# A change to a kernel

A Trainium2 kernel in raw Bass. Each change is traced through the code before it is run; then its result is given, and at the end why.

## The inputs

From the reference program:

~~~python
kernel_name = 'mk_conv_attn_hybrid_d4_conv_nchw128_r4_ca248a'
~~~

The reference program's inputs, by name, type and shape:

~~~text
x: float32 [16, 32, 16, 16]
L0_conv_A: float32 [16, 16]
L0_conv_Bm: float32 [16, 64]
L0_conv_Cm: float32 [64, 16]
L0_conv_D: float32 [64]
L0_conv_W_in: float32 [64, 32]
L0_conv_b_in: float32 [64]
L0_conv_W_out: float32 [32, 64]
L0_conv_b_out: float32 [32]
L0_conv_gamma: float32 [32]
L0_conv_beta: float32 [32]
L1_conv_w1: float32 [16, 32]
L1_conv_b1: float32 [16]
L1_conv_a1: float32 []
L1_conv_w2: float32 [16, 32]
L1_conv_b2: float32 [16]
L1_conv_a2: float32 []
L1_conv_wa: float32 [32, 32]
L1_conv_ba: float32 [32]
L1_conv_aa: float32 []
L2_attn_wq: float32 [32, 32]
L2_attn_wk: float32 [32, 32]
L2_attn_wv: float32 [32, 32]
L2_attn_wo: float32 [32, 32]
L2_attn_lora_A_q: float32 [8, 32]
L2_attn_lora_B_q: float32 [32, 8]
L2_attn_lora_A_k: float32 [8, 32]
L2_attn_lora_B_k: float32 [32, 8]
L2_attn_lora_A_v: float32 [8, 32]
L2_attn_lora_B_v: float32 [32, 8]
L2_ffn_W: float32 [32, 32]
L2_ffn_V: float32 [32, 32]
L2_ffn_gamma: float32 [32]
L2_ffn_beta: float32 [32]
L3_attn_fwd_in_proj: float32 [32, 164]
L3_attn_fwd_conv_w: float32 [96, 4]
L3_attn_fwd_conv_b: float32 [96]
L3_attn_fwd_A_log: float32 [4]
L3_attn_fwd_dt_bias: float32 [4]
L3_attn_fwd_D: float32 [4]
L3_attn_fwd_norm_w: float32 [64]
L3_attn_fwd_out_proj: float32 [64, 32]
L3_attn_bwd_in_proj: float32 [32, 164]
L3_attn_bwd_conv_w: float32 [96, 4]
L3_attn_bwd_conv_b: float32 [96]
L3_attn_bwd_A_log: float32 [4]
L3_attn_bwd_dt_bias: float32 [4]
L3_attn_bwd_D: float32 [4]
L3_attn_bwd_norm_w: float32 [64]
L3_attn_bwd_out_proj: float32 [64, 32]
L3_ffn_ffn_w1: float32 [33, 19, 32, 128]
L3_ffn_ffn_b1: float32 [33, 19, 128]
L3_ffn_ffn_w2: float32 [33, 19, 128, 32]
L3_ffn_ffn_b2: float32 [33, 19, 32]
L3_ffn_wq: float32 [33, 19, 32, 32]
L3_ffn_wk: float32 [33, 19, 32, 32]
L3_ffn_wv: float32 [33, 19, 32, 32]
L3_ffn_wo: float32 [33, 19, 32, 32]
L3_ffn_attn_mask: bool [33, 19]
L3_ffn_ffn_mask: bool [33, 19]
~~~

## The kernel

This version passes the check below. Parts that the changes do not touch are left out, as marked.

~~~python
from contextlib import ExitStack
import numpy as np
import concourse.bass as bass
from concourse import mybir
ALU = mybir.AluOpType
ACT = mybir.ActivationFunctionType
F32 = mybir.dt.float32
BF16 = mybir.dt.bfloat16
U32 = mybir.dt.uint32
I32 = mybir.dt.int32
AX = mybir.AxisListType.X
P = 128
B, C, T = 16, 32, 256
G = P // C
J = B // G
N = J * T
HALF = N // 2
TT = T // P
HEADS = 4
HD = C // HEADS
E2 = 2 * C
NS = 16
PH = E2 // HEADS
K = 4
NB, NOPS, HID = 33, 19, 128
ARENA = 29696
STATES = B * (T + 1)
BANKS = 8
STEP_BANK = HALF // B
assert BANKS * STEP_BANK == T
UNITS = 3 * B
STEPS = (4, 3, 3)
assert np.prod(STEPS) >= NB
EPS = 1e-5
MASKED = -1e30
ROWS = 2 * G * HEADS
WEIGHTS = [
    ("ident", P), ("centre", P), ("avg_by_group", G), ("block", P), ("eps", 1), ("one", 1),
    ("L0_W_in", P), ("L0_BmT", P), ("L0_AT", P), ("L0_Cm", P), ("L0_W_outT", P),
    ("L0_D", 1), ("L0_b_in", 1), ("L0_W_inT", E2), ("L0_beta", 1), ("L0_gamma", 1), ("L0_b_out", 1),
# ... lines 41 to 53 left out
COL = {}
NW = 0
# ... lines 56 to 58 left out
CONSTS = [("identb", P), ("zeros", P), ("mask_above", P), ("mask_below", P), ("zeros2", P)]
CCOL = {}
NC = 0
# ... lines 62 to 64 left out
def hybrid_block(nc, x, weights, consts, w1, b1, w2, b2, wq, wk, wv, wo, attn_mask, ffn_mask, out):
    with ExitStack() as ctx:
        def sb(name, shape, dt=F32):
            return ctx.enter_context(nc.sbuf_tensor(name, shape, dt))
        class Signals(dict):
            def __missing__(self, what):
                self[what] = ctx.enter_context(nc.semaphore("s_" + what.replace(" ", "_")))
                return self[what]
        s = Signals()
        class Chain:
            def __init__(self, eng, sem):
                self.eng, self.sem, self.n = eng, sem, 0
            def __call__(self, ins):
                self.n += 1
                ins.then_inc(self.sem, 1)
                self.eng.wait_ge(self.sem, self.n)
        ps = ctx.enter_context(nc.psum_tensor("ps", [P, 8, HALF], F32))
        wsb = sb("wsb", [P, NW])
        csb = sb("csb", [P, NC], BF16)
        def W(name, rows=P):
            at, w = COL[name]
            return wsb[0:rows, at:at + w]
        def CB(name, rows=P):
            at, w = CCOL[name]
            return csb[0:rows, at:at + w]
        def CB_pair(first, second):
            assert CCOL[first][0] + CCOL[first][1] == CCOL[second][0]
            return csb[:, CCOL[first][0]:CCOL[second][0] + CCOL[second][1]]
        def banks(a, b):
            return ps[:, a:b, :].rearrange("p a b -> p (a b)")
        X = sb("X", [P, N])
        xc = sb("xc", [P, N])
        sq = sb("sq", [P, N])
        sigma = sb("sigma", [P, J * TT * G])
        xn = sb("xn", [P, N])
        u_w = sb("u_w", [P, P])
# ... lines 101 to 107 left out
        mv = sb("mv", [P, J, 2])
        rstd = sb("rstd", [P, J])
        prob = sb("prob", [P, 2, 3 * HALF])
        prob6 = prob[:].rearrange("p a (b c) -> p (a b) c", c=HALF)
        oat = sb("oat", [P, N])
        lora = sb("lora", [P, 3, P])
# ... lines 114 to 118 left out
            def __init__(self):
                self.at = 0
            def __call__(self, *dims):
                n = int(np.prod(dims))
                v = arena[:, self.at:self.at + n]
                self.at += n
                assert self.at <= ARENA - STATES
                names = " ".join("abcd"[:len(dims)])
                if len(dims) == 1:
                    return v
                return v.rearrange(f"p ({names}) -> p {names}", **dict(zip("abcd", dims)))
# ... lines 130 to 144 left out
        fst = sb("fst", [P, 8])
# ... lines 146 to 170 left out
        Xj = X[:].rearrange("p (j t) -> p j t", j=J)
        def halves(t):
            return [t[:, h * HALF:(h + 1) * HALF] for h in range(2)]
        def norm_tensor(pe, n):
            for h in range(2):
                pe.wait_ge(s["X ready"], n + 1)
                nc.tensor.matmul(ps[:, h, :], W("centre"), halves(X)[h], start=True, stop=True).then_inc(s["centred"], 1)
            for h in range(2):
                pe.wait_ge(s["squares"], 2 * n + h + 1)
                for jt in range(h * 4, h * 4 + 4):
                    mm = nc.tensor.matmul(ps[:, 6 + h, jt * G:(jt + 1) * G], sq[:, jt * P:(jt + 1) * P], W("avg_by_group"),
                                          start=True, stop=True)
                mm.then_inc(s["variance"], 1)
            for h in range(2):
                pe.wait_ge(s["1/sigma"], 2 * n + h + 1)
                for jt in range(h * 4, h * 4 + 4):
                    mm = nc.tensor.matmul(ps[:, 2 + h, (jt % 4) * P:(jt % 4 + 1) * P],
                                          sq[:, jt * P:(jt + 1) * P], W("ident"),
                                          start=True, stop=True)
                mm.then_inc(s["1/sigma rows"], 1)
        def norm_vector(dve, n):
            for h in range(2):
                dve.wait_ge(s["squares"], 2 * n + h + 1)
                nc.vector.tensor_copy(halves(xc)[h], ps[:, h, :]).then_inc(s["centred copy"], 1)
            for h in range(2):
                dve.wait_ge(s["sigma"], 2 * n + h + 1)
                cols = sigma[:, h * 4 * G:(h + 1) * 4 * G]
                nc.vector.reciprocal(cols, cols).then_inc(s["1/sigma by token"], 1)
                dve.wait_ge(s["1/sigma by token"], 2 * n + h + 1)
                nc.vector.tensor_copy(halves(sq)[h].rearrange("p (a c) -> p a c", c=C),
                                      cols.unsqueeze(2).to_broadcast([P, 4 * G, C])).then_inc(s["1/sigma"], 1)
            for h in range(2):
                dve.wait_ge(s["1/sigma rows"], 2 * n + h + 1)
                dve.wait_ge(s["centred copy"], 2 * n + h + 1)
                nc.vector.tensor_tensor(halves(xn)[h], halves(xc)[h], ps[:, 2 + h, :], ALU.mult).then_inc(s["normalised"], 1)
        def norm_scalar(act, n):
            act.preload_act_table(ACT.Sqrt)
            for h in range(2):
                act.wait_ge(s["centred"], 2 * n + h + 1)
                nc.scalar.activation(halves(sq)[h], ps[:, h, :], ACT.Square).then_inc(s["squares"], 1)
            for h in range(2):
                act.wait_ge(s["variance"], 2 * n + h + 1)
                cols = slice(h * 4 * G, (h + 1) * 4 * G)
                nc.scalar.activation(sigma[:, cols], ps[:, 6 + h, cols], ACT.Sqrt, bias=W("eps")).then_inc(s["sigma"], 1)
        xnj = xn[:].rearrange("p (j t) -> p j t", j=J)
        def bank_fill(n, k, g, rows, w_in):
            mm = nc.tensor.matmul(ps[0:rows, k, g * P:(g + 1) * P], w_in[:, C * g:C * g + rows],
                                  xnj[:, :, STEP_BANK * k:STEP_BANK * (k + 1)], start=(g == 0), stop=True, skip_group_check=True)
            if g == G - 1:
                mm.then_inc(s["bank filled"], 1)
        def bank_out(k, g, rows, w_out):
            mm = nc.tensor.matmul(ps[C * g:C * g + C, k, 0:P], w_out, states[0:rows, g, :, STEP_BANK * k + 1:STEP_BANK * (k + 1) + 1],
                                  start=True, stop=True)
            if g == G - 1:
                mm.then_inc(s["bank out"], 1)
        def step_columns(k, rows, t):
            return ps[0:rows, k, :].rearrange("p (b t) -> p b t", t=STEP_BANK)[:, :, t]
        def recur_tensor(pe, n, rows, w_in, w_state, w_out):
            for t in range(T):
                k, r = t // STEP_BANK, t % STEP_BANK
                if r == 0 and n == 0:
                    pe.wait_ge(s["bank biased"], k + 1)
                if t > 0:
                    pe.wait_ge(s["state"], n * T + t)
                nc.tensor.matmul(step_columns(k, rows, r), w_state, states[0:rows, :, :, t].rearrange("p g j -> p (g j)"),
                                 start=False, stop=True, skip_group_check=True).then_inc(s["pre-state"], 1)
                if k > 0 and r in (4, 7, 10, 13):
                    bank_out(k - 1, (r - 4) // 3, rows, w_out)
                if k < BANKS - 1 and r in (17, 20, 23, 26):
                    if n == 0 and k + 1 == 6 and r == 17:
                        pe.wait_ge(s["L0 skip added"], 2)
                    if n == 1 and STEP_BANK * (k + 1) == P and r == 17:
                        pe.wait_ge(s["F input"], 2)
                    bank_fill(n, k + 1, (r - 17) // 3, rows, w_in)
            pe.wait_ge(s["state"], (n + 1) * T)
            for g in range(G):
                bank_out(BANKS - 1, g, rows, w_out)
        def recur_scalar(act, n, rows, func):
            for t in range(T):
                act.wait_ge(s["pre-state"], n * T + t + 1)
                nc.scalar.activation(states[0:rows, :, :, t + 1].rearrange("p g j -> p (g j)"),
                                     step_columns(t // STEP_BANK, rows, t % STEP_BANK), func).then_inc(s["state"], 1)
        def add_bank_out(dve, n, k):
            dve.wait_ge(s["bank out"], BANKS * n + k + 1)
            cols = Xj[:, :, STEP_BANK * k:STEP_BANK * (k + 1)]
            return nc.vector.tensor_tensor(cols, cols, ps[:, k, 0:P].rearrange("p (j t) -> p j t", j=J), ALU.add)
        def gate(dve, link, d, j):
            dve.wait_ge(s["M products"], 3 * B * d + 12 * (j + 1))
            link(nc.vector.scalar_tensor_tensor(yg[:, j, :], xf[:, j, :], W(("fwd", "bwd")[d] + "_D"), ps[:, 6 + j % 2, :],
                                                ALU.mult, ALU.add))
            dve.wait_ge(s["M z"], 4 * (d + 1))
            nc.vector.tensor_tensor(yg[:, j, :], yg[:, j, :], zf[:, j, :], ALU.mult).then_inc(s["M y"], 1)
        def decay_part(link, d, part):
            rows, dst = cs[ROWS * d:ROWS * (d + 1), :, :], c3[ROWS * part:ROWS * (part + 1), :, :]
            link(nc.vector.tensor_copy(dst, rows))
            if part < 2:
                link(nc.vector.tensor_tensor(rows, rows, dst, ALU.subtract))
        def decay_operand(d, k):
            sums = c3[:, :, 1 - d:1 - d + T]
            if k < G:
                return nc.vector.tensor_scalar(key_side[d][k // 2][:, k % 2, :].rearrange("p (j t) -> p j t", j=J), sums,
                                               W("key_rows")[:, k:k + 1], W("query_ones")[:, k:k + 1], ALU.mult, ALU.add)
            h = k - G
            return nc.vector.tensor_scalar(query_side[d][:, h, :].rearrange("p (j t) -> p j t", j=J), sums,
                                           W("query_rows")[:, h:h + 1], W("key_minus_ones")[:, h:h + 1], ALU.mult, ALU.add)
# ... lines 276 to 327 left out
        M_BLOCKS = (((0, 0), (0, 1), (1, 1)), ((0, 0), (1, 0), (1, 1)))
        block = ctx.enter_context(nc.Block())
# ... lines 330 to 345 left out
            def attention(i, op, n):
                for m, w in enumerate((wq, wk, wv, wo)):
                    sp.dma_start(w4[:, m, :], w[bass.ds(i, 1), bass.ds(op, 1), :, :].rearrange("a b c d -> (a b) c d")
                                 .to_broadcast([G, C, C])).then_inc(s["R attention weights"], 16)
            def feed_forward(i, op, n, step):
                at = (bass.ds(i, 1), bass.ds(op, 1))
                sp.dma_start(w1s, w1[at[0], at[1], :, :].rearrange("a b c d -> (a b) c d").to_broadcast([G, C, HID]))\
                    .then_inc(s["R first weights"], 16)
                sp.wait_ge(s["R ffn written"], n * 2)
                sp.dma_start(b1s, b1[at[0], at[1], :].rearrange("a b (c d) -> (a b c) d", d=1)).then_inc(s["R ffn weights"], 16)
                sp.dma_start(w2s, w2[at[0], at[1], :, :].rearrange("a b c d -> (a b c) d")).then_inc(s["R ffn weights"], 16)
                sp.dma_start(b2s, b2[at[0], at[1], :].rearrange("a b (c d) -> (a b) c d", d=1).to_broadcast([G, C, 1]))\
                    .then_inc(s["R ffn weights"], 16)
# ... lines 359 to 363 left out
        def _(pe):
# ... lines 365 to 367 left out
            nc.tensor.matmul(ps[0:E2, 5, 0:1], W("L0_W_inT", C), W("L0_beta", C), start=True, stop=True).then_inc(s["L0 folds"], 1)
            pe.wait_ge(s["L0 z bias"], 1)
            nc.tensor.matmul(ps[:, 4, 2 * P:3 * P], W("L0_W_in", E2), d_wout[:], start=True, stop=True)
            nc.tensor.matmul(ps[:, 5, 2:3], W("L0_BmT", E2), z_b[:], start=True, stop=True)
            nc.tensor.matmul(ps[:, 5, 1:2], d_wout[:], z_b[:], start=True, stop=True).then_inc(s["L0 folds"], 1)
            norm_tensor(pe, 0)
            pe.wait_ge(s["L0 weights"], 1)
            pe.wait_ge(s["normalised"], 2)
            for g in range(G):
                bank_fill(0, 0, g, NS, u_w[:])
            for h in range(2):
                nc.tensor.matmul(ps[:, 6 + h, :], g2[:], halves(xn)[h], start=True, stop=True).then_inc(s["L0 skip"], 1)
            recur_tensor(pe, 0, NS, u_w[:], W("L0_AT", NS)[:, 0:NS], g1[0:NS, 0:C])
            pe.wait_ge(s["weights loaded"], 16)
            for i, w in enumerate("qkv"):
                mm = nc.tensor.matmul(ps[:, 0, i * P:(i + 1) * P], W("L2_A_" + w, HD), W(f"L2_B_{w}T", HD), start=True, stop=True)
            mm.then_inc(s["lora products"], 1)
            pe.wait_ge(s["gn done"], 1)
            for i, w in enumerate(("L1_w2T", "L1_w1T", "L1_waT")):
                for h in range(2):
                    nc.tensor.matmul(ps[:, 2 * i + h, :], W(w), halves(xn)[h], start=True, stop=True).then_inc(s["L1 proj"], 1)
            queries = pm[:, 1, :].rearrange("p (j t) -> p j t", j=J)
            pe.wait_ge(s["L1 prelu"], 2)
# ... lines 391 to 444 left out
            for u in range(UNITS + 5):
# ... lines 446 to 488 left out
                if u >= 7 and (u - 7) % 3 == 0:
                    b = (u - 7) // 3
                    pe.wait_ge(s["L2 attended"], b + 1)
                    nc.tensor.matmul(ps[C * (b % G):C * (b % G) + C, 6 + b % 2, T:2 * T], W("L2_wo_by_head"),
                                     oat[:, (b % G) * T:(b % G + 1) * T], start=True, stop=True).then_inc(s["L2 out"], 1)
            norm_tensor(pe, 2)
            pe.wait_ge(s["normalised"], 6)
            for h in range(2):
                nc.tensor.matmul(ps[:, 4 + h, :], W("F_WT"), halves(xn)[h], start=True, stop=True).then_inc(s["F proj"], 1)
            pe.wait_ge(s["F row stats"], 1)
            nc.tensor.matmul(ps[:, 6, 0:2], W("avg_g"), fst[:, 0:2], start=True, stop=True).then_inc(s["F stats"], 1)
            pe.wait_ge(s["F input"], 1)
            for g in range(G):
                bank_fill(1, 0, g, C, W("ident"))
            recur_tensor(pe, 1, C, W("ident"), W("F_VT", C)[:, 0:C], W("ident", C)[:, 0:C])
            norm_tensor(pe, 3)
            pe.wait_ge(s["normalised"], 8)
            for h in range(2):
                mm = nc.tensor.matmul(ps[0:2 * ROWS, 4 + h, :], W("M_dtW"), halves(xn)[h], start=True, stop=True)
            mm.then_inc(s["M dt proj"], 1)
            def project_x(d):
                off = (K - 1) * d
                for gp in range(2):
                    for h in range(2):
                        for gl in range(2):
                            mm = nc.tensor.matmul(ps[E2 * gl:E2 * (gl + 1), 2 * gp + h, :], wx[:, d, :],
                                                  xs[:, 2 * h:2 * h + 2, 2 * gp + gl, off:off + T], start=True, stop=True)
                        mm.then_inc(s["M x proj"], 1)
            def project_z(d):
                for gp in range(2):
                    for h in range(2):
                        nc.tensor.matmul(ps[:, 2 * gp + h, :], W(("fwd", "bwd")[d] + "_z")[:, gp * P:(gp + 1) * P], halves(xn)[h],
                                         start=True, stop=True).then_inc(s["M z proj"], 1)
            def project_out(d):
                pe.wait_ge(s["M squares"], J * (d + 1))
                for bank, lhs, rhs, done in ((4, W("avg_e"), zf, s["M mean squares"]), (6, wout[:, d, :], yg, s["M out"])):
                    for h in range(2):
                        for gp in range(2):
                            mm = nc.tensor.matmul(ps[2 * C * gp:2 * C * (gp + 1), bank + h, :], lhs,
                                                  rhs[:, 2 * h:2 * h + 2, gp * T:(gp + 1) * T], start=True, stop=True)
                        mm.then_inc(done, 1)
# ... lines 530 to 674 left out
            def feed_forward(i, op, n, step):
                for k in range(2 * G):
                    if k >= 4:
                        done = s["R relu scalar"] if k % 2 == 0 else s["R relu vector"]
                        pe.wait_ge(done, n * 4 + (k - 4) // 2 + 1)
                    if k < G:
                        pe.wait_ge(s["R first weights spread"], n * G + (k + 1))
                    nc.tensor.matmul(ps[:, k % 4, :], w1z[:, k % G, :], halves(xn)[k // G], start=True, stop=True)\
                        .then_inc(s["R hidden"], 1)
                    if k in (5, 7):
                        h = (k - 5) // 2
                        pe.wait_ge(s["R ffn weights"], n * 48 + 48)
                        for name in ("R relu scalar", "R relu vector"):
                            pe.wait_ge(s[name], n * 4 + (2 * h + 2))
                        for g in range(G):
                            nc.tensor.matmul(ps[C * g:C * g + C, 4 + h, :], w2s, hidden[:, G * h + g, :], start=True, stop=True)\
                                .then_inc(s["R ffn out"], 1)
            routed("tensor", pe, attention, feed_forward)
        @block.scalar
        def _(act):
            norm_scalar(act, 0)
            act.preload_act_table(ACT.Tanh)
            recur_scalar(act, 0, NS, ACT.Tanh)
            act.wait_ge(s["gn stats"], 1)
            nc.scalar.activation(rstd[:], mv[:, :, 1], ACT.Sqrt, bias=W("eps")).then_inc(s["gn sigma"], 1)
            for i, bias in enumerate(("L1_b2", "L1_b1", "L1_ba")):
                act.wait_ge(s["L1 proj"], 2 * i + 2)
                nc.scalar.activation(pr[:, i, :], ps[:, 2 * i:2 * i + 2, :].rearrange("p a b -> p (a b)"), ACT.Identity,
                                     bias=W(bias)).then_inc(s["L1 biased"], 1)
            act.preload_act_table(ACT.Exp)
            for b in range(B + 2):
                if b < B:
                    act.wait_ge(s["L1 minus max"], b + 1)
# ... lines 708 to 713 left out
                if b == 1:
                    act.wait_ge(s["values turned"], 1)
                    nc.scalar.activation(vt[:].rearrange("p a b -> p (a b)"), banks(6, 8), ACT.Copy).then_inc(s["values by token"], 1)
                if b >= 2:
                    v = b - 2
# ... lines 719 to 724 left out
            def keys_scalar(g):
                for h in range(HEADS):
                    gh = g * HEADS + h
                    ins = nc.scalar.activation(kz[:, gh, :, :].rearrange("p j t -> p (j t)"), qk[:, 1, :], ACT.Copy,
                                               scale=W("head_mask")[:, gh:gh + 1])
                ins.then_inc(s["L2 keys scalar"], 1)
            keys_scalar(0)
            act.wait_ge(s["L2 proj"], 5)
            nc.scalar.activation(vt[:].rearrange("p a b -> p (a b)"), banks(0, 2), ACT.Copy).then_inc(s["L2 values by token"], 1)
            act.preload_act_table(ACT.Exp)
            for u in range(UNITS + 2):
                if u == 1:
                    keys_scalar(2)
# ... lines 738 to 753 left out
                    nc.scalar.activation(prob6[:, v % 6, :], ps[:, 3 + v % 3, :], ACT.Copy).then_inc(s["L2 turned saved"], 1)
            norm_scalar(act, 2)
            act.wait_ge(s["F variance"], 1)
            nc.scalar.activation(fst[:, 3:4], fst[:, 3:4], ACT.Sqrt, bias=W("eps")).then_inc(s["F sigma"], 1)
            act.preload_act_table(ACT.Sigmoid)
            recur_scalar(act, 1, C, ACT.Sigmoid)
            norm_scalar(act, 3)
            rows = 2 * ROWS
            act.wait_ge(s["M dt steps"], 1)
            nc.scalar.activation(drow[0:rows, 1, :], drow[0:rows, 1, :], ACT.Exp).then_inc(s["M dt exp"], 1)
            nc.scalar.activation(fst[0:rows, 4:5], W("M_A_log", rows), ACT.Exp).then_inc(s["M dt exp"], 1)
            act.wait_ge(s["M dt exp"], 1)
            nc.scalar.activation(drow[0:rows, 1, :], drow[0:rows, 1, :], ACT.Ln, bias=W("one", rows)).then_inc(s["M dt log"], 1)
            act.preload_act_table(ACT.Silu)
            def gates(d):
                for k in range(4):
                    gp, h = k // 2, k % 2
                    act.wait_ge(s["M z proj"], 4 * d + k + 1)
                    nc.scalar.activation(zf[:, 2 * h:2 * h + 2, gp * T:(gp + 1) * T],
                                         ps[:, k, :].rearrange("p (j t) -> p j t", j=2), ACT.Silu).then_inc(s["M z"], 1)
            def sigmas(d):
                for h in range(2):
                    act.wait_ge(s["M mean squares"], 2 * d + h + 1)
                    nc.scalar.activation(halves(oat)[h], halves(oat)[h] if d == 0 else ps[:, 4 + h, :], ACT.Sqrt, bias=W("eps"))\
                        .then_inc(s["M sigma"], 1)
            def squares(d, j):
                act.wait_ge(s["M y"], J * d + j + 1)
                nc.scalar.activation(zf[:, j, :], yg[:, j, :], ACT.Square).then_inc(s["M squares"], 1)
            gates(0)
            for d in range(2):
# ... lines 784 to 792 left out
                if d == 0:
                    act.wait_ge(s["M dt turned"], 1)
                    nc.scalar.activation(dtt.rearrange("p a b -> p (a b)"), ps[:, 6, :], ACT.Copy).then_inc(s["M dt by token"], 1)
                if d == 1:
                    for h in range(2):
                        act.wait_ge(s["M mean squares"], h + 1)
                        nc.scalar.activation(halves(oat)[h], ps[:, 4 + h, :], ACT.Copy).then_inc(s["M mean squares saved"], 1)
                act.wait_ge(s["M bc"], 2 * d + 1)
                nc.scalar.activation(bp, banks(4, 6), ACT.Silu, bias=W(name + "_bB")).then_inc(s["M B"], 1)
                act.wait_ge(s["M bc"], 2 * d + 2)
                nc.scalar.activation(cp, banks(6, 8), ACT.Silu, bias=W(name + "_bC")).then_inc(s["M C"], 1)
                if d == 1:
                    gates(1)
                act.preload_act_table(ACT.Exp)
                for n in range(3 * B):
                    count = 3 * B * d + n
                    act.wait_ge(s["M exponent"], count + 1)
                    if count >= 3:
                        act.wait_ge(s["M gram"], count - 2)
                    nc.scalar.activation(decay[:, n % 3, :], ps[:, n % 4, :], ACT.Exp).then_inc(s["M decay"], 1)
                    if n % 12 == 6 and n > 12:
                        squares(d, n // 12 - 1)
                    if d == 1 and n == 2:
                        act.wait_ge(s["M mean squares saved"], 2)
                        sigmas(0)
                        act.preload_act_table(ACT.Exp)
                squares(d, J - 1)
                act.preload_act_table(ACT.Silu if d == 0 else ACT.Sqrt)
            act.wait_ge(s["M forward added"], 1)
            sigmas(1)
            norm_scalar(act, 4)
            def attention(i, op, n):
                for m, dst in enumerate((rq[:, 0, :], rq[:, 1, :], oat[:])):
                    act.wait_ge(s["R proj"], n * 3 + (m + 1))
                    nc.scalar.activation(dst, banks(2 * m, 2 * m + 2), ACT.Copy).then_inc(s["R copied"], 1)
                act.wait_ge(s["R values turned"], n + 1)
                nc.scalar.activation(vt[:].rearrange("p a b -> p (a b)"), banks(6, 8), ACT.Copy).then_inc(s["R values by token"], 1)
                for b in range(B):
                    act.wait_ge(s["R scores T"], n * B + (b + 1))
                    if b >= 2:
                        act.wait_ge(s["R pv"], n * B + (b - 1))
                    nc.scalar.activation(prob[:, b % 2, 0:HALF], ps[:, b % 4, :], ACT.Exp, scale=C ** -0.5).then_inc(s["R exp"], 1)
            def feed_forward(i, op, n, step):
                act.preload_act_table(ACT.Relu)
                act.wait_ge(s["R ffn weights"], n * 48 + 48)
                for k in range(0, 2 * G, 2):
                    act.wait_ge(s["R hidden"], n * 8 + (k + 1))
                    nc.scalar.activation(hidden[:, k, :], ps[:, k % 4, :], ACT.Relu, bias=b1s).then_inc(s["R relu scalar"], 1)
            routed("scalar", act, attention, feed_forward)
        @block.vector
        def _(dve):
# ... lines 844 to 851 left out
            nc.vector.scalar_tensor_tensor(u_w[:], ps[:, 4, 0:P], W("L0_gamma"), W("block"), ALU.mult, ALU.mult)
            nc.vector.tensor_tensor(g1[:], W("block"), ps[:, 4, P:2 * P], ALU.mult).then_inc(s["L0 z bias"], 1)
            dve.wait_ge(s["L0 folds"], 2)
            nc.vector.scalar_tensor_tensor(g2[:], ps[:, 4, 2 * P:3 * P], W("L0_gamma"), W("block"), ALU.mult, ALU.mult)
            nc.vector.tensor_copy(u_b[:], ps[:, 5, 2:3])
            nc.vector.tensor_tensor(o_b[:], W("L0_b_out"), ps[:, 5, 1:2], ALU.add).then_inc(s["L0 weights"], 1)
            norm_vector(dve, 0)
            def bias_bank(k):
                dve.wait_ge(s["bank filled"], k + 1)
                nc.vector.tensor_scalar(ps[0:NS, k, :], ps[0:NS, k, :], u_b[0:NS], None, ALU.add).then_inc(s["bank biased"], 1)
            bias_bank(0)
            for h in range(2):
# ... lines 864 to 886 left out
            for j in range(J):
                ins = nc.vector.bn_aggr(mv[:, j, :], bn6[:, j, :])
            ins.then_inc(s["gn stats"], 1)
            dve.wait_ge(s["lora products"], 1)
            nc.vector.tensor_copy(lora[:].rearrange("p a b -> p (a b)"), ps[:, 0, 0:3 * P])
            dve.wait_ge(s["gn sigma"], 1)
            link(nc.vector.reciprocal(rstd[:], rstd[:]))
            for j in range(J):
                ins = nc.vector.tensor_scalar(xn[:, j * T:(j + 1) * T], Xj[:, j, :], mv[:, j, 0:1], rstd[:, j:j + 1],
                                              ALU.subtract, ALU.mult)
            ins.then_inc(s["gn done"], 1)
            for i, w in enumerate("qkv"):
                link(nc.vector.scalar_tensor_tensor(wqkv[:, i, :], lora[:, i, :], 2.0,
# ... lines 900 to 907 left out
            def prelu(i, slope):
                dve.wait_ge(s["L1 biased"], i + 1)
                link(nc.vector.tensor_scalar(pm[:, i, :], pr[:, i, :], 0.0, W(slope), ALU.min, ALU.mult))
                nc.vector.scalar_tensor_tensor(pm[:, i, :], pr[:, i, :], 0.0, pm[:, i, :], ALU.max, ALU.add)\
                    .then_inc(s["L1 prelu"], 1)
# ... lines 913 to 949 left out
            def keys_vector(g):
                for h in range(HEADS):
                    gh = g * HEADS + h
                    ins = nc.vector.tensor_scalar(kz[:, gh, :, :].rearrange("p j t -> p (j t)"), qk[:, 1, :],
                                                  W("head_mask")[:, gh:gh + 1], None, ALU.mult)
                ins.then_inc(s["L2 keys"], 1)
            for u in range(UNITS + 6):
# ... lines 957 to 976 left out
                if u >= 6 and (u - 6) % 3 == 0 and (u - 6) // 3 < B:
                    b = (u - 6) // 3
                    dve.wait_ge(s["L2 pv"], b + 1)
                    if b >= G:
                        dve.wait_ge(s["L2 out"], b - G + 1)
                    nc.vector.tensor_copy(oat[:, (b % G) * T:(b % G + 1) * T], ps[:, 6 + b % 2, 0:T]).then_inc(s["L2 attended"], 1)
                if u >= 8 and (u - 8) % 3 == 0:
                    b = (u - 8) // 3
                    dve.wait_ge(s["L2 out"], b + 1)
                    rows = X[C * (b % G):C * (b % G) + C, (b // G) * T:(b // G + 1) * T]
                    ins = nc.vector.tensor_tensor(rows, rows, ps[C * (b % G):C * (b % G) + C, 6 + b % 2, T:2 * T], ALU.add)
                    ins.then_inc(s["L2 added"] if b < B - 1 else s["X ready"], 1)
            norm_vector(dve, 2)
            for h in range(2):
# ... lines 991 to 998 left out
            link(nc.vector.tensor_tensor(fst[:, 4:5], fst[:, 2:3], fst[:, 2:3], ALU.mult))
            nc.vector.tensor_tensor(fst[:, 3:4], fst[:, 3:4], fst[:, 4:5], ALU.subtract).then_inc(s["F variance"], 1)
            dve.wait_ge(s["F sigma"], 1)
            link(nc.vector.reciprocal(fst[:, 3:4], fst[:, 3:4]))
            link(nc.vector.tensor_tensor(fst[:, 5:6], fst[:, 3:4], W("F_gamma"), ALU.mult))
            link(nc.vector.tensor_tensor(fst[:, 6:7], fst[:, 2:3], fst[:, 5:6], ALU.mult))
            link(nc.vector.tensor_tensor(fst[:, 6:7], W("F_beta"), fst[:, 6:7], ALU.subtract))
# ... lines 1006 to 1049 left out
            for d, name in enumerate(("fwd", "bwd")):
# ... lines 1051 to 1054 left out
                def times_dt(q):
                    dve.wait_ge(s["M x turned"], 4 * d + q + 1)
                    for i in range(2):
                        ins = nc.vector.tensor_tensor(
                            xdt[:, 2 * q:2 * q + 2].rearrange("p a g (q i) e -> p a (g q) (i e)", i=2)
                            [:, :, :, i * (C + PH):i * (C + PH) + PH],
                            ps[:, q, :].rearrange("p (a r e) -> p a r e", a=2, e=2 * PH)[:, :, :, i * PH:(i + 1) * PH],
                            dtt[:, 2 * q:2 * q + 2, :].rearrange("p a (r i) -> p a r i", i=2)
                            [:, :, d * ROWS // 2:d * ROWS // 2 + 2 * G, i:i + 1].to_broadcast([P, 2, 2 * G, PH]), ALU.mult)
                    return ins
                def split_b(g):
                    nc.vector.tensor_scalar(bz[:, g, :, :].rearrange("p j t -> p (j t)"), bp, W("group_mask")[:, g:g + 1],
                                            None, ALU.mult).then_inc(s["M B split"], 1)
# ... lines 1068 to 1073 left out
                for n in range(3 * B):
# ... lines 1075 to 1095 left out
                    if d == 1 and n % 12 == 8:
                        dve.wait_ge(s["M sigma"], 2)
                        cols = slice((n // 12) * T, (n // 12 + 1) * T)
                        link(nc.vector.reciprocal(oat[:, cols], oat[:, cols]))
                        link(nc.vector.tensor_tensor(projected[:, cols], projected[:, cols], oat[:, cols], ALU.mult))
                        ins = nc.vector.tensor_tensor(X[:, cols], X[:, cols], projected[:, cols], ALU.add)
                        if n == 44:
                            ins.then_inc(s["M forward added"], 1)
                gate(dve, link, d, J - 1)
            for h in range(2):
                dve.wait_ge(s["M sigma"], 2 + h + 1)
                link(nc.vector.reciprocal(halves(oat)[h], halves(oat)[h]))
                dve.wait_ge(s["M out"], 2 + h + 1)
                link(nc.vector.tensor_tensor(halves(oat)[h], halves(oat)[h], ps[:, 6 + h, :], ALU.mult))
                ins = nc.vector.tensor_tensor(halves(X)[h], halves(X)[h], halves(oat)[h], ALU.add)
            ins.then_inc(s["X ready"], 1)
            norm_vector(dve, 4)
            dve.wait_ge(s["normalised"], 10)
            picks = s["first of tokens"]
            def pick(n):
                nc.vector.transpose(h0[:], xn[0:C, 0:C]).then_inc(picks, 1)
                dve.wait_ge(picks, n * 3 + 1)
                dve.sem_inc(s["vector pick step"], 1)
                nc.vector.max(best[:], h0[0:1, 0:NOPS]).then_inc(picks, 1)
                dve.wait_ge(picks, n * 3 + 2)
                dve.sem_inc(s["vector pick step"], 1)
                nc.vector.max_index(op_at[:], best[:], h0[0:1, 0:NOPS]).then_inc(picks, 1)
                dve.wait_ge(picks, n * 3 + 3)
                nc.vector.memset(h0[0:1, 0:1], 0.0).then_inc(s["op picked"], 1)
# ... lines 1125 to 1156 left out
            def feed_forward(i, op, n, step):
                dve.wait_ge(s["R first weights"], n * 16 + 16)
                for g in range(G):
                    nc.vector.tensor_scalar(w1z[:, g, :], w1s, W("group_mask")[:, g:g + 1], None, ALU.mult)\
                        .then_inc(s["R first weights spread"], 1)
                dve.wait_ge(s["R ffn weights"], n * 48 + 48)
                def out_half(h):
                    dve.wait_ge(s["R ffn out"], n * 8 + 4 * (h + 1))
                    nc.vector.tensor_scalar(halves(xn)[h], ps[:, 4 + h, :], b2s, None, ALU.add).then_inc(s["R ffn written"], 1)
                for k in range(1, 2 * G, 2):
                    if k == 2 * G - 1:
                        out_half(0)
                        dve.wait_ge(s["R ffn written"], n * 2 + 1)
                        pick(step)
                    dve.wait_ge(s["R hidden"], n * 8 + (k + 1))
                    nc.vector.tensor_scalar(hidden[:, k, :], ps[:, k % 4, :], b1s, 0.0, ALU.add, ALU.max)\
                        .then_inc(s["R relu vector"], 1)
                out_half(1)
                dve.wait_ge(s["R ffn written"], n * 2 + 2)
# ... lines 1176 to 1178 left out
def _grouped(w):
    out = np.zeros((P, P), np.float32)
    for g in range(G):
        out[C * g:C * g + w.shape[0], C * g:C * g + w.shape[1]] = w
    return out
def _slots(v):
    out = np.zeros(v.shape[:-1] + (G, C), np.float32)
    out[..., :, :v.shape[-1]] = v[..., None, :]
    return out.reshape(v.shape[:-1] + (P,))
def _pack(a):
    w = np.zeros((P, NW), np.float32)
    def put(name, v):
        at, width = COL[name]
        v = np.asarray(v, np.float32)
        if v.ndim == 1:
            v = v[:, None]
        assert v.shape[1] == width, (name, v.shape)
        w[:v.shape[0], at:at + width] = v
# ... lines 1197 to 1202 left out
    put("avg_g", np.tile(np.eye(C), (G, G)) / G)
# ... lines 1204 to 1212 left out
    put("L0_W_in", np.tile(a["L0_conv_W_in"], (1, G)))
# ... lines 1214 to 1216 left out
    put("L0_W_outT", np.tile(a["L0_conv_W_out"].T, (1, G)))
# ... lines 1218 to 1221 left out
    put("L0_gamma", np.tile(a["L0_conv_gamma"], G))
    put("L0_b_out", np.tile(a["L0_conv_b_out"], G))
# ... lines 1224 to 1232 left out
    for n in "qkv":
        put(f"L2_A_{n}", np.tile(a["L2_attn_lora_A_" + n], (1, G)))
        put(f"L2_B_{n}T", np.tile(a["L2_attn_lora_B_" + n].T, (1, G)))
    freq = (1.0 / np.float32(10000.0) ** (np.arange(0, HD, 2, dtype=np.float32) / HD)).astype(np.float32)
    angle = np.arange(T, dtype=np.float32)[:, None] * freq[None, :]
    put("cos", np.tile(np.repeat(np.cos(angle), 2, axis=1).T, (P // HD, 1)))
    put("sin", np.tile(np.repeat(np.sin(angle), 2, axis=1).T, (P // HD, 1)))
    put("F_WT", _grouped(a["L2_ffn_W"].T))
    put("F_VT", _grouped(a["L2_ffn_V"].T))
    put("F_gamma", np.tile(a["L2_ffn_gamma"], G))
    put("F_beta", np.tile(a["L2_ffn_beta"], G))
    dtw, dtb, alog = (np.zeros(n + (2, 2, G, HEADS), np.float32) for n in ((P,), (), ()))
    for d, name in enumerate(("fwd", "bwd")):
        m = {k: a[f"L3_attn_{name}_{k}"] for k in ("in_proj", "conv_w", "conv_b", "A_log", "dt_bias", "D", "norm_w", "out_proj")}
        taps = m["conv_w"].T if d == 0 else m["conv_w"].T[::-1]
        put(name + "_proj", np.tile(m["in_proj"][:, E2:2 * E2 + 2 * NS], (K, 1)))
# ... lines 1249 to 1253 left out
        put(name + "_bx", np.tile(m["conv_b"][:E2], 2))
        put(name + "_bB", _slots(m["conv_b"][E2:E2 + NS]))
        put(name + "_bC", _slots(m["conv_b"][E2 + NS:]))
        put(name + "_D", np.tile(np.repeat(m["D"], PH), 2))
        put(name + "_norm", np.tile(m["norm_w"], 2))
# ... lines 1259 to 1268 left out
    use, group, head = (v.reshape(-1) for v in np.meshgrid(range(2), range(G), range(HEADS), indexing="ij"))
    of_group, of_head = group[:, None] == np.arange(G), head[:, None] == np.arange(HEADS)
    for name, v in (("key_rows", of_group * use[:, None]), ("query_ones", of_group * (1 - use[:, None])),
                    ("query_rows", of_head * (1 - use[:, None])), ("key_minus_ones", -1 * of_head * use[:, None])):
        put(name, np.tile(v, (3, 1)))
    put("avg_e", np.repeat(np.repeat(np.eye(2), E2, axis=0), C, axis=1) / E2)
    return w
def _pack_consts(dtype):
    c = np.zeros((P, NC), np.float32)
    def put(name, v):
        at, width = CCOL[name]
        c[:v.shape[0], at:at + width] = v
    r = np.arange(P)
    put("identb", np.eye(P))
    put("mask_above", np.where(r[None, :] > r[:, None], MASKED, 0))
    put("mask_below", np.where(r[None, :] < r[:, None], MASKED, 0))
    return c.astype(dtype)
def _words(mask):
    padded = np.zeros(mask.shape + (4,), np.uint8)
    padded[..., 0] = mask.view(np.uint8)
    return padded.view(np.int32)[..., 0]
def kernel(**inputs):
# ... lines 1291 to 1303 left out
    args = {k: nc.dram_tensor(k, v.shape, mybir.dt.from_np(v.dtype), kind="ExternalInput").ap() for k, v in arrays.items()}
    args["out"] = nc.dram_tensor("out", (B, C, 16, 16), F32, kind="ExternalOutput").ap()
# ... lines 1306 to 1308 left out
~~~

## The check

Each version is built for the chip and then run in the instruction-level simulator with its race detector on. The run must end, and the outputs must be finite and agree with the reference within bounds. A version can fail by a data race, a semaphore race, a deadlock, NaN or inf, wrong values, a read of memory that it has not written, or a refusal by the build. The simulator fills memory that was never written with NaN and refuses most reads of bytes that still belong to an earlier tile. The race detector takes semaphore waits and drains, with what follows from them, as order. Queue order serves between TensorE's matmuls and transposes, except in the row-tile case below; on another engine it does not order a compute instruction's write after an earlier compute instruction's read, whatever the distance. It also counts as data races, when nothing orders them, two engines on one PSUM bank and 32-partition quadrant, reads included; two matmuls from different row tiles of one tiling mode into one bank and quadrant; and two Pool instructions in which different Q7 cores both read or both write the same 16 partitions, the cores being counted from each operand's start partition. A wait on an engine's compute instruction covers its earlier compute instructions. Most reads of SBUF or PSUM bytes last written under another tensor's name are refused, padding included.

## Change 1, to the kernel above

~~~diff
--- before.py
+++ after.py
@@ -34,6 +34,7 @@
 EPS = 1e-5
 MASKED = -1e30
 ROWS = 2 * G * HEADS
+EXP_LN = "natural_log_exp_and_others"
 WEIGHTS = [
     ("ident", P), ("centre", P), ("avg_by_group", G), ("block", P), ("eps", 1), ("one", 1),
     ("L0_W_in", P), ("L0_BmT", P), ("L0_AT", P), ("L0_Cm", P), ("L0_W_outT", P),
@@ -177,47 +178,31 @@
                 nc.tensor.matmul(ps[:, h, :], W("centre"), halves(X)[h], start=True, stop=True).then_inc(s["centred"], 1)
             for h in range(2):
                 pe.wait_ge(s["squares"], 2 * n + h + 1)
-                for jt in range(h * 4, h * 4 + 4):
-                    mm = nc.tensor.matmul(ps[:, 6 + h, jt * G:(jt + 1) * G], sq[:, jt * P:(jt + 1) * P], W("avg_by_group"),
-                                          start=True, stop=True)
-                mm.then_inc(s["variance"], 1)
-            for h in range(2):
-                pe.wait_ge(s["1/sigma"], 2 * n + h + 1)
-                for jt in range(h * 4, h * 4 + 4):
-                    mm = nc.tensor.matmul(ps[:, 2 + h, (jt % 4) * P:(jt % 4 + 1) * P],
-                                          sq[:, jt * P:(jt + 1) * P], W("ident"),
-                                          start=True, stop=True)
-                mm.then_inc(s["1/sigma rows"], 1)
+                nc.tensor.matmul(ps[:, 6 + h, :], W("block"), halves(sq)[h], start=True, stop=True).then_inc(s["variance"], 1)
         def norm_vector(dve, n):
             for h in range(2):
-                dve.wait_ge(s["squares"], 2 * n + h + 1)
-                nc.vector.tensor_copy(halves(xc)[h], ps[:, h, :]).then_inc(s["centred copy"], 1)
-            for h in range(2):
-                dve.wait_ge(s["sigma"], 2 * n + h + 1)
-                cols = sigma[:, h * 4 * G:(h + 1) * 4 * G]
-                nc.vector.reciprocal(cols, cols).then_inc(s["1/sigma by token"], 1)
-                dve.wait_ge(s["1/sigma by token"], 2 * n + h + 1)
-                nc.vector.tensor_copy(halves(sq)[h].rearrange("p (a c) -> p a c", c=C),
-                                      cols.unsqueeze(2).to_broadcast([P, 4 * G, C])).then_inc(s["1/sigma"], 1)
-            for h in range(2):
-                dve.wait_ge(s["1/sigma rows"], 2 * n + h + 1)
-                dve.wait_ge(s["centred copy"], 2 * n + h + 1)
-                nc.vector.tensor_tensor(halves(xn)[h], halves(xc)[h], ps[:, 2 + h, :], ALU.mult).then_inc(s["normalised"], 1)
+                dve.wait_ge(s["1/sigma"], 2 * n + h + 1)
+                nc.vector.tensor_tensor(halves(xn)[h], halves(sq)[h], ps[:, h, :], ALU.mult).then_inc(s["normalised"], 1)
         def norm_scalar(act, n):
-            act.preload_act_table(ACT.Sqrt)
+            act.preload_act_table_set(EXP_LN)
             for h in range(2):
                 act.wait_ge(s["centred"], 2 * n + h + 1)
-                nc.scalar.activation(halves(sq)[h], ps[:, h, :], ACT.Square).then_inc(s["squares"], 1)
+                nc.scalar.activation(halves(sq)[h], ps[:, h, :], ACT.Square, scale=C ** -0.5).then_inc(s["squares"], 1)
             for h in range(2):
                 act.wait_ge(s["variance"], 2 * n + h + 1)
-                cols = slice(h * 4 * G, (h + 1) * 4 * G)
-                nc.scalar.activation(sigma[:, cols], ps[:, 6 + h, cols], ACT.Sqrt, bias=W("eps")).then_inc(s["sigma"], 1)
+                nc.scalar.activation(halves(sq)[h], ps[:, 6 + h, :], ACT.Ln, bias=W("eps")).then_inc(s["log variance"], 1)
+                act.wait_ge(s["log variance"], 2 * n + h + 1)
+                nc.scalar.activation(halves(sq)[h], halves(sq)[h], ACT.Exp, scale=-0.5).then_inc(s["1/sigma"], 1)
         xnj = xn[:].rearrange("p (j t) -> p j t", j=J)
-        def bank_fill(n, k, g, rows, w_in):
-            mm = nc.tensor.matmul(ps[0:rows, k, g * P:(g + 1) * P], w_in[:, C * g:C * g + rows],
-                                  xnj[:, :, STEP_BANK * k:STEP_BANK * (k + 1)], start=(g == 0), stop=True, skip_group_check=True)
-            if g == G - 1:
-                mm.then_inc(s["bank filled"], 1)
+        def fills(n, k, g):
+            return G * (BANKS * n + k) + g
+        def bank_fill(pe, n, k, g, rows, w_in):
+            group = slice(C * g, C * (g + 1))
+            if g > 0:
+                pe.wait_ge(s["bank filled"], fills(n, k, g))
+            nc.tensor.matmul(ps[0:rows, k, g * P:(g + 1) * P], w_in[group, C * g:C * g + rows],
+                             xnj[group, :, STEP_BANK * k:STEP_BANK * (k + 1)], start=(g == 0), stop=True, skip_group_check=True)\
+                .then_inc(s["bank filled"], 1)
         def bank_out(k, g, rows, w_out):
             mm = nc.tensor.matmul(ps[C * g:C * g + C, k, 0:P], w_out, states[0:rows, g, :, STEP_BANK * k + 1:STEP_BANK * (k + 1) + 1],
                                   start=True, stop=True)
@@ -230,6 +215,8 @@
                 k, r = t // STEP_BANK, t % STEP_BANK
                 if r == 0 and n == 0:
                     pe.wait_ge(s["bank biased"], k + 1)
+                if r == 0 and n == 1:
+                    pe.wait_ge(s["bank filled"], fills(n, k, G))
                 if t > 0:
                     pe.wait_ge(s["state"], n * T + t)
                 nc.tensor.matmul(step_columns(k, rows, r), w_state, states[0:rows, :, :, t].rearrange("p g j -> p (g j)"),
@@ -241,7 +228,7 @@
                         pe.wait_ge(s["L0 skip added"], 2)
                     if n == 1 and STEP_BANK * (k + 1) == P and r == 17:
                         pe.wait_ge(s["F input"], 2)
-                    bank_fill(n, k + 1, (r - 17) // 3, rows, w_in)
+                    bank_fill(pe, n, k + 1, (r - 17) // 3, rows, w_in)
             pe.wait_ge(s["state"], (n + 1) * T)
             for g in range(G):
                 bank_out(BANKS - 1, g, rows, w_out)
@@ -374,7 +361,7 @@
             pe.wait_ge(s["L0 weights"], 1)
             pe.wait_ge(s["normalised"], 2)
             for g in range(G):
-                bank_fill(0, 0, g, NS, u_w[:])
+                bank_fill(pe, 0, 0, g, NS, u_w[:])
             for h in range(2):
                 nc.tensor.matmul(ps[:, 6 + h, :], g2[:], halves(xn)[h], start=True, stop=True).then_inc(s["L0 skip"], 1)
             recur_tensor(pe, 0, NS, u_w[:], W("L0_AT", NS)[:, 0:NS], g1[0:NS, 0:C])
@@ -499,7 +486,7 @@
             nc.tensor.matmul(ps[:, 6, 0:2], W("avg_g"), fst[:, 0:2], start=True, stop=True).then_inc(s["F stats"], 1)
             pe.wait_ge(s["F input"], 1)
             for g in range(G):
-                bank_fill(1, 0, g, C, W("ident"))
+                bank_fill(pe, 1, 0, g, C, W("ident"))
             recur_tensor(pe, 1, C, W("ident"), W("F_VT", C)[:, 0:C], W("ident", C)[:, 0:C])
             norm_tensor(pe, 3)
             pe.wait_ge(s["normalised"], 8)
@@ -695,13 +682,15 @@
             norm_scalar(act, 0)
             act.preload_act_table(ACT.Tanh)
             recur_scalar(act, 0, NS, ACT.Tanh)
+            act.preload_act_table_set(EXP_LN)
             act.wait_ge(s["gn stats"], 1)
-            nc.scalar.activation(rstd[:], mv[:, :, 1], ACT.Sqrt, bias=W("eps")).then_inc(s["gn sigma"], 1)
+            nc.scalar.activation(rstd[:], mv[:, :, 1], ACT.Ln, bias=W("eps")).then_inc(s["gn log"], 1)
+            act.wait_ge(s["gn log"], 1)
+            nc.scalar.activation(rstd[:], rstd[:], ACT.Exp, scale=-0.5).then_inc(s["gn sigma"], 1)
             for i, bias in enumerate(("L1_b2", "L1_b1", "L1_ba")):
                 act.wait_ge(s["L1 proj"], 2 * i + 2)
                 nc.scalar.activation(pr[:, i, :], ps[:, 2 * i:2 * i + 2, :].rearrange("p a b -> p (a b)"), ACT.Identity,
                                      bias=W(bias)).then_inc(s["L1 biased"], 1)
-            act.preload_act_table(ACT.Exp)
             for b in range(B + 2):
                 if b < B:
                     act.wait_ge(s["L1 minus max"], b + 1)
@@ -731,7 +720,6 @@
             keys_scalar(0)
             act.wait_ge(s["L2 proj"], 5)
             nc.scalar.activation(vt[:].rearrange("p a b -> p (a b)"), banks(0, 2), ACT.Copy).then_inc(s["L2 values by token"], 1)
-            act.preload_act_table(ACT.Exp)
             for u in range(UNITS + 2):
                 if u == 1:
                     keys_scalar(2)
@@ -754,7 +742,9 @@
                     nc.scalar.activation(prob6[:, v % 6, :], ps[:, 3 + v % 3, :], ACT.Copy).then_inc(s["L2 turned saved"], 1)
             norm_scalar(act, 2)
             act.wait_ge(s["F variance"], 1)
-            nc.scalar.activation(fst[:, 3:4], fst[:, 3:4], ACT.Sqrt, bias=W("eps")).then_inc(s["F sigma"], 1)
+            nc.scalar.activation(fst[:, 3:4], fst[:, 3:4], ACT.Ln, bias=W("eps")).then_inc(s["F log"], 1)
+            act.wait_ge(s["F log"], 1)
+            nc.scalar.activation(fst[:, 3:4], fst[:, 3:4], ACT.Exp, scale=-0.5).then_inc(s["F sigma"], 1)
             act.preload_act_table(ACT.Sigmoid)
             recur_scalar(act, 1, C, ACT.Sigmoid)
             norm_scalar(act, 3)
@@ -774,8 +764,10 @@
             def sigmas(d):
                 for h in range(2):
                     act.wait_ge(s["M mean squares"], 2 * d + h + 1)
-                    nc.scalar.activation(halves(oat)[h], halves(oat)[h] if d == 0 else ps[:, 4 + h, :], ACT.Sqrt, bias=W("eps"))\
-                        .then_inc(s["M sigma"], 1)
+                    nc.scalar.activation(halves(oat)[h], halves(oat)[h] if d == 0 else ps[:, 4 + h, :], ACT.Ln, bias=W("eps"))\
+                        .then_inc(s["M log"], 1)
+                    act.wait_ge(s["M log"], 2 * d + h + 1)
+                    nc.scalar.activation(halves(oat)[h], halves(oat)[h], ACT.Exp, scale=-0.5).then_inc(s["M sigma"], 1)
             def squares(d, j):
                 act.wait_ge(s["M y"], J * d + j + 1)
                 nc.scalar.activation(zf[:, j, :], yg[:, j, :], ACT.Square).then_inc(s["M squares"], 1)
@@ -803,7 +795,7 @@
                 nc.scalar.activation(cp, banks(6, 8), ACT.Silu, bias=W(name + "_bC")).then_inc(s["M C"], 1)
                 if d == 1:
                     gates(1)
-                act.preload_act_table(ACT.Exp)
+                act.preload_act_table_set(EXP_LN)
                 for n in range(3 * B):
                     count = 3 * B * d + n
                     act.wait_ge(s["M exponent"], count + 1)
@@ -815,9 +807,9 @@
                     if d == 1 and n == 2:
                         act.wait_ge(s["M mean squares saved"], 2)
                         sigmas(0)
-                        act.preload_act_table(ACT.Exp)
                 squares(d, J - 1)
-                act.preload_act_table(ACT.Silu if d == 0 else ACT.Sqrt)
+                if d == 0:
+                    act.preload_act_table(ACT.Silu)
             act.wait_ge(s["M forward added"], 1)
             sigmas(1)
             norm_scalar(act, 4)
@@ -833,7 +825,6 @@
                         act.wait_ge(s["R pv"], n * B + (b - 1))
                     nc.scalar.activation(prob[:, b % 2, 0:HALF], ps[:, b % 4, :], ACT.Exp, scale=C ** -0.5).then_inc(s["R exp"], 1)
             def feed_forward(i, op, n, step):
-                act.preload_act_table(ACT.Relu)
                 act.wait_ge(s["R ffn weights"], n * 48 + 48)
                 for k in range(0, 2 * G, 2):
                     act.wait_ge(s["R hidden"], n * 8 + (k + 1))
@@ -857,7 +848,7 @@
             nc.vector.tensor_tensor(o_b[:], W("L0_b_out"), ps[:, 5, 1:2], ALU.add).then_inc(s["L0 weights"], 1)
             norm_vector(dve, 0)
             def bias_bank(k):
-                dve.wait_ge(s["bank filled"], k + 1)
+                dve.wait_ge(s["bank filled"], fills(0, k, G))
                 nc.vector.tensor_scalar(ps[0:NS, k, :], ps[0:NS, k, :], u_b[0:NS], None, ALU.add).then_inc(s["bank biased"], 1)
             bias_bank(0)
             for h in range(2):
@@ -888,9 +879,8 @@
                 ins = nc.vector.bn_aggr(mv[:, j, :], bn6[:, j, :])
             ins.then_inc(s["gn stats"], 1)
             dve.wait_ge(s["lora products"], 1)
-            nc.vector.tensor_copy(lora[:].rearrange("p a b -> p (a b)"), ps[:, 0, 0:3 * P])
+            link(nc.vector.tensor_copy(lora[:].rearrange("p a b -> p (a b)"), ps[:, 0, 0:3 * P]))
             dve.wait_ge(s["gn sigma"], 1)
-            link(nc.vector.reciprocal(rstd[:], rstd[:]))
             for j in range(J):
                 ins = nc.vector.tensor_scalar(xn[:, j * T:(j + 1) * T], Xj[:, j, :], mv[:, j, 0:1], rstd[:, j:j + 1],
                                               ALU.subtract, ALU.mult)
@@ -999,7 +989,6 @@
             link(nc.vector.tensor_tensor(fst[:, 4:5], fst[:, 2:3], fst[:, 2:3], ALU.mult))
             nc.vector.tensor_tensor(fst[:, 3:4], fst[:, 3:4], fst[:, 4:5], ALU.subtract).then_inc(s["F variance"], 1)
             dve.wait_ge(s["F sigma"], 1)
-            link(nc.vector.reciprocal(fst[:, 3:4], fst[:, 3:4]))
             link(nc.vector.tensor_tensor(fst[:, 5:6], fst[:, 3:4], W("F_gamma"), ALU.mult))
             link(nc.vector.tensor_tensor(fst[:, 6:7], fst[:, 2:3], fst[:, 5:6], ALU.mult))
             link(nc.vector.tensor_tensor(fst[:, 6:7], W("F_beta"), fst[:, 6:7], ALU.subtract))
@@ -1096,7 +1085,6 @@
                     if d == 1 and n % 12 == 8:
                         dve.wait_ge(s["M sigma"], 2)
                         cols = slice((n // 12) * T, (n // 12 + 1) * T)
-                        link(nc.vector.reciprocal(oat[:, cols], oat[:, cols]))
                         link(nc.vector.tensor_tensor(projected[:, cols], projected[:, cols], oat[:, cols], ALU.mult))
                         ins = nc.vector.tensor_tensor(X[:, cols], X[:, cols], projected[:, cols], ALU.add)
                         if n == 44:
@@ -1104,7 +1092,6 @@
                 gate(dve, link, d, J - 1)
             for h in range(2):
                 dve.wait_ge(s["M sigma"], 2 + h + 1)
-                link(nc.vector.reciprocal(halves(oat)[h], halves(oat)[h]))
                 dve.wait_ge(s["M out"], 2 + h + 1)
                 link(nc.vector.tensor_tensor(halves(oat)[h], halves(oat)[h], ps[:, 6 + h, :], ALU.mult))
                 ins = nc.vector.tensor_tensor(halves(X)[h], halves(X)[h], halves(oat)[h], ALU.add)
~~~

### Trace

1. Hunks in order.
 - A constant `EXP_LN` is added.
 - `norm_tensor`: four small variance matmuls per half become one `W("block")` matmul into bank 6+h. The transposes into banks 2, 3 go.
 - `norm_vector`: the xc copy, reciprocal and broadcast go. One product of sq and bank h remains.
 - `norm_scalar`: Square gets a scale, then Ln and Exp into sq, with semaphore "log variance".
 - `bank_fill`: K shrinks from 128 to 32 partitions, every fill increments "bank filled", and g > 0 waits. `fills` counts.
 - `recur_tensor`: a wait for n == 1. Three call sites gain `pe`.
 - Scalar queue: rstd, fst column 3 and oat use Ln/Exp, with semaphores "gn log", "F log", "M log". Table preloads change.
 - Vector queue: `bias_bank` count, a linked lora copy, four reciprocals removed.

2. Norm arithmetic. Is the variance still a group mean? Square gives (x/√32)² = x²/32. `block` multiplies folded weights as a mask in `u_w`, so its in-group entries act as ones; its packing line is left out. A block-diagonal sum over 32 rows gives the mean, already spread over all channels of the group. Then exp(-0.5·ln(var+eps)) = 1/sigma. The old transposes only turned the already spread 1/sigma from token rows to channel rows. The product with bank h, the centred value, matches the old xc times 1/sigma.

3. Norm operands. The matmul output [128, 512] fp32 is exactly one 2 KiB bank. The vector product has one SBUF and one PSUM input, which is legal. Ln reads PSUM and writes SBUF; bias `W("eps")` is [P,1]. Nothing stands against these forms.

4. Does Ln overwrite sq while PE reads it? Ln on half h waits `s["variance"], 2 * n + h + 1`, signalled by the matmul that reads that half. For n=0: 1, 2; n=4: 9, 10. Exp in place waits "log variance" at the same number. DVE waits "1/sigma" before reading. Each of these semaphores has two increments per norm, so the counts hold.

5. Does the next Square overwrite sq under the DVE read? Square waits "centred", whose matmul waits "X ready" n+1. That is signalled by later DVE work, or by work covered by it, after "normalised". The recurrence between norms adds more waits of the same kind. Closed for the printed norms.

6. Bank sharing in the norm. ACT reads bank h in Square before the squares→variance→log→1/sigma path, so DVE reads bank h afterwards. ACT may then read bank 7 while DVE reads bank 0: different banks. PE writes bank 6+h after "squares"; ACT reads it after "variance". The new DVE reading of banks 0 and 1 lasts until "normalised"; PE refills bank 0 after `s["normalised"], 2` for n=0, and waits 6 and 8 in the next printed cases. Norm 1's consumer and the routed attention are left out.

7. Were removed waits guarding xn? The old xn write waited for PE's "1/sigma rows". The new one waits for ACT, which waited for PE's "variance", later in PE order than any earlier-layer matmul reading xn. So older xn readers on PE remain covered. The old xc ordering went with xc.

8. `bank_fill` values. For g=2: `w_in[64:96, 64:64+rows]` against `xnj[64:96, :, ...]`. Formerly all 128 rows were contracted. `u_w` is masked by block and ident is diagonal, so the other rows contributed zeros. The product is unchanged. Start partitions 0, 32, 64, 96 are permitted row tiles; the moving size is 4×32 = 128 columns, matching g*P.

9. Different row tiles now write quadrant 0 of one bank, which the check treats as a race unless ordered. The Trainium skill on PSUM says two TensorE writes from different row tiles of one tiling mode to one bank and quadrant at the same time collide. Values: STEP_BANK is 32, G is 4, BANKS 8. n=0, k=0: g=1 waits 1, g=2 waits 2, g=3 waits 3, each after the previous fill's increment. n=0, k=7: g=1 waits 29, g=3 waits 31, final 32. n=1, k=0: g=1 waits 33, final 36. n=1, k=7: final 64. Each wait stands directly before the matmul, so fills are serial.

10. Does the state matmul on row tile 0 race fill g=3 on tile 96? For n=0 it waits "bank biased" k+1, and `bias_bank` waits `fills(0, k, G)` = 4(k+1). For n=1 the new wait is `fills(1, k, G)`: 36 for k=0, 52 for k=4, 64 for k=7. Both close it. `bank_out` uses row tile 0 on bank k-1, whose fills were waited for long before. During r = 17 to 26 the state matmuls write bank k and the fills bank k+1.

11. Is the g=0 fill ordered against its bank's earlier use? n=0: banks 0, 1 by "normalised"; banks 6, 7 by "L0 skip added" 2 at k+1=6. n=1: bank 0 by "F input" 1, banks 4 onward by "F input" 2 at k+1=4. Increments of "bank filled" also cannot swap: g=0 of bank k+1 is issued after bank k's completed count was waited for at r=0.

12. Accumulation bits. g=0 has start=True, clearing quadrant 0 of the bank; g=1..3 then overwrite disjoint clear columns and set bits. The state matmul with start=False adds. Same as before.

13. rstd. ACT waits "gn stats", writes Ln, waits "gn log" 1, then Exp signals "gn sigma". DVE reads rstd and mv after it, and "gn sigma" implies the bn_aggr writes. The removed linked reciprocal also covered the lora copy; the copy is now linked itself, so `wqkv` reads completed bytes.

14. fst. F variance → Ln → "F log" → Exp → "F sigma" → product with F_gamma. Column 2 was finished before the linked square. Column 3 is already inverse. Closed.

15. oat. "M log" waits are 1, 2 and then 3, 4, each one increment earlier satisfied. At n = 8, 20, 32, 44 DVE waits "M sigma" 2 and reads the inverse directly. Does the unlinked first product read `projected` too early? Its writer is left out. In the final loop, X from n=44 is covered by "M forward added" → `sigmas(1)` → "M sigma" 3. sigmas(1) overwrites oat only after that signal, so the earlier DVE reads are complete.

16. Tables. The Trainium skill on ScalarE says `natural_log_exp_and_others` holds both exp and ln, and that relu, copy and identity are in every set; the back end inserts any missing load. Dropping the Relu and Exp preloads therefore leaves the functions available. Silu is still preloaded before d=1. The signature of `preload_act_table_set` is not visible, so no verdict rests on it.

17. Deadlock: PE's new waits name only its own already issued fills, and ACT's only its own Ln. No cycle arises.

18. Weighing: no printed line fails. The riskiest new access is the four row-tiled fills into quadrant 0, closed by `pe.wait_ge(s["bank filled"], fills(n, k, g))` and, for the state matmul, by `fills(n, k, G)`. Residual risk lies in the left-out consumers of norm 1, in `projected`, and in the argmax pick's sensitivity to Ln/Exp rounding. The forecast is a pass.

Verdict before the run: it passes the check (chance of passing: 82 in 100).

### Result

The version passed the check.

## Why change 1 passed

A near version failed with a data race:

~~~text
RaceCondition: Single-core race (core 0)
READ(lora) without proper synchronization with prior op WRITE(lora) which is DVE instruction #107, but this READ is only synchronized with DVE instructions through #106.
Prior Instruction I-6465 : DVE TensorCopy wait:S[s_lora_products]>=1 out=[dt.float32@lora_set:[[384, 128], [1, 384]]] in=[dt.float32@ps_set:[[4096, 128], [1, 384]]] 
[cut]
~~~

From that version to this one (the hunks that bear on the fault; 8 others are left out):

~~~diff
--- before.py
+++ after.py
@@ -194,9 +195,13 @@
                 nc.scalar.activation(halves(sq)[h], halves(sq)[h], ACT.Exp, scale=-0.5).then_inc(s["1/sigma"], 1)
         xnj = xn[:].rearrange("p (j t) -> p j t", j=J)
-        def bank_fill(n, k, g, rows, w_in):
-            mm = nc.tensor.matmul(ps[0:rows, k, g * P:(g + 1) * P], w_in[:, C * g:C * g + rows],
-                                  xnj[:, :, STEP_BANK * k:STEP_BANK * (k + 1)], start=(g == 0), stop=True, skip_group_check=True)
-            if g == G - 1:
-                mm.then_inc(s["bank filled"], 1)
+        def fills(n, k, g):
+            return G * (BANKS * n + k) + g
+        def bank_fill(pe, n, k, g, rows, w_in):
+            group = slice(C * g, C * (g + 1))
+            if g > 0:
+                pe.wait_ge(s["bank filled"], fills(n, k, g))
+            nc.tensor.matmul(ps[0:rows, k, g * P:(g + 1) * P], w_in[group, C * g:C * g + rows],
+                             xnj[group, :, STEP_BANK * k:STEP_BANK * (k + 1)], start=(g == 0), stop=True, skip_group_check=True)\
+                .then_inc(s["bank filled"], 1)
         def bank_out(k, g, rows, w_out):
             mm = nc.tensor.matmul(ps[C * g:C * g + C, k, 0:P], w_out, states[0:rows, g, :, STEP_BANK * k + 1:STEP_BANK * (k + 1) + 1],
@@ -211,4 +216,6 @@
                 if r == 0 and n == 0:
                     pe.wait_ge(s["bank biased"], k + 1)
+                if r == 0 and n == 1:
+                    pe.wait_ge(s["bank filled"], fills(n, k, G))
                 if t > 0:
                     pe.wait_ge(s["state"], n * T + t)
@@ -843,5 +849,5 @@
             norm_vector(dve, 0)
             def bias_bank(k):
-                dve.wait_ge(s["bank filled"], k + 1)
+                dve.wait_ge(s["bank filled"], fills(0, k, G))
                 nc.vector.tensor_scalar(ps[0:NS, k, :], ps[0:NS, k, :], u_b[0:NS], None, ALU.add).then_inc(s["bank biased"], 1)
             bias_bank(0)
@@ -874,5 +880,5 @@
             ins.then_inc(s["gn stats"], 1)
             dve.wait_ge(s["lora products"], 1)
-            nc.vector.tensor_copy(lora[:].rearrange("p a b -> p (a b)"), ps[:, 0, 0:3 * P])
+            link(nc.vector.tensor_copy(lora[:].rearrange("p a b -> p (a b)"), ps[:, 0, 0:3 * P]))
             dve.wait_ge(s["gn sigma"], 1)
             for j in range(J):
~~~

The place that most easily breaks is the Vector queue around `lora`. In the starting kernel the copy into `lora` was unlinked, but `link(nc.vector.reciprocal(rstd[:], rstd[:]))` followed it. That link's wait covered every earlier Vector instruction, the copy included. The change removes the reciprocal, since rstd now arrives inverted from Exp. The copy therefore needs its own wait, supplied by `link(nc.vector.tensor_copy(lora[:]...))`, before `scalar_tensor_tensor(wqkv[:, i, :], lora[:, i, :], ...)` reads it.

The near version lacked that link. Its message names the Vector TensorCopy #107 that waits on `s_lora_products` and writes `lora`, with the read synchronised only through #106. #106 is likely the last `bn_aggr`, reached through "gn stats" and "gn sigma". The deciding rule is the check's: waits and drains, not Vector queue order, make order, and a wait on a compute instruction covers the earlier compute instructions of that engine.

The row-tiled fills are new relative to the near version too. The same check counts different row tiles of one tiling mode in one bank and quadrant as a race unless ordered. `pe.wait_ge(s["bank filled"], fills(n, k, g))` serialises them, and the `fills(n, k, G)` waits (for n = 0 through `bias_bank`) protect the state matmuls. What happens without those waits is not run.

On a chip. No chip run of this version is shown, and a pass in the simulator leaves that open.

The trace in hindsight. The forecast was right. Step 13 decided it: the removed reciprocal's link had covered the `lora` copy, and the copy is now linked. Steps 9 and 10 close the fills; their counts 29, 31, 32, 33, 36, 52 and 64 recompute.

Step 15 is false at "the unlinked first product": `link(nc.vector.tensor_tensor(projected...` is linked, and what it lost is the link before it. Its "each one increment earlier satisfied" is also false: waits 1, 2, 3, 4 are each met by the Ln issued just before.

Steps such as 2 (packing of `block`), 6 and 7 (norm 1, routed users) and 15 (writer of `projected`) leaned partly on left-out lines. The pass settles, for the simulator, the doubts about norm 1, `projected` and pick rounding.

To carry over. When a linked Vector instruction is removed, list the earlier unlinked Vector reads and writes that its wait also covered, and check that each still has a wait or a drain before the first later read of bytes it wrote, or write to bytes it read or wrote. When fills are split over row tiles of one tiling mode into one bank and quadrant, check a completion wait or a drain between each pair and before the next matmul of another tile into that bank and quadrant.
